# Gate path of the mixer: two-row gate matmul and tanh, then a spread to all partitions through a DRAM bounce on the SP queue

A Trainium2 kernel in raw Bass, reviewed for correctness before it was run.

## The reference

~~~python
import numpy as np
import jax
import jax.numpy as jnp
def _softmax(x, axis=-1):
    return jax.nn.softmax(x, axis=axis)
def _gelu(x):
    return jax.nn.gelu(x, approximate=True)
def _silu(x):
    return jax.nn.silu(x)
def _sigmoid(x):
    return jax.nn.sigmoid(x)
def _layernorm(x, axis=-1, eps=1e-05):
    m = jnp.mean(x, axis=axis, keepdims=True)
    v = jnp.var(x, axis=axis, keepdims=True)
    return (x - m) / jnp.sqrt(v + eps)
def _scatter_add(tgt, idx, src, axis=0):
    return tgt.at[idx].add(src)
def _segment_sum(src, seg, n):
    return jax.ops.segment_sum(src, seg, n)
kernel_name = 'mk_prb_d1_jaxref_r8_c88366'
def setup_inputs(seed: int=0):
    np.random.seed(seed)
    _w = jnp.asarray
    def _L0_attn_setup():
        import jax, jax.numpy as jnp
        import numpy as np
        import math
        H = 128
        S = 16
        K = 4
        INNER = 2 * H
        BATCH, L = (2, 512)
        def _linrec_combine(c1, c2):
            a1, b1 = c1
            a2, b2 = c2
            return (a1 * a2, a2 * b1 + b2)
        key = jax.random.key(seed)
        ks = jax.random.split(key, 8)
        x = jax.random.normal(ks[0], (BATCH, L, H), dtype=jnp.float32)
        W_in = jax.random.normal(ks[1], (2 * INNER, H), dtype=jnp.float32) * 0.02
        conv_w = jax.random.normal(ks[2], (INNER, 1, K), dtype=jnp.float32) * 0.1
        conv_b = jnp.zeros((INNER,), dtype=jnp.float32)
        W_x = jax.random.normal(ks[3], (2 * S + INNER, INNER), dtype=jnp.float32) * 0.02
        W_dt = jax.random.normal(ks[4], (INNER, INNER), dtype=jnp.float32) * 0.02
        u = jax.random.uniform(ks[5], (INNER,), dtype=jnp.float32)
        b_dt = jnp.exp(u * (math.log(0.1) - math.log(0.001)) + math.log(0.001))
        A_log = jnp.log(jnp.broadcast_to(jnp.arange(1, S + 1, dtype=jnp.float32), (INNER, S)))
        D = jnp.ones((INNER,), dtype=jnp.float32)
        W_out = jax.random.normal(ks[6], (H, INNER), dtype=jnp.float32) * 0.02
        return {'x': x, 'W_in': W_in, 'conv_w': conv_w, 'conv_b': conv_b, 'W_x': W_x, 'W_dt': W_dt, 'b_dt': b_dt, 'A_log': A_log, 'D': D, 'W_out': W_out}
    _L0_attn_in = _L0_attn_setup()
    def _L0_ffn_setup():
        import jax, jax.numpy as jnp
        import numpy as np
        B, S, D = (4, 256, 128)
        E, H, TOP_K = (8, 256, 2)
        key = jax.random.key(seed)
        k_x, k_g, k_w1, k_w2, k_w3 = jax.random.split(key, 5)
        s_d = 1.0 / np.sqrt(D)
        s_h = 1.0 / np.sqrt(H)
        return {'x': jax.random.normal(k_x, (B, S, D), dtype=jnp.float32), 'w_gate': jax.random.normal(k_g, (D, E), dtype=jnp.float32) * s_d, 'w1': jax.random.normal(k_w1, (E, D, H), dtype=jnp.float32) * s_d, 'w3': jax.random.normal(k_w3, (E, D, H), dtype=jnp.float32) * s_d, 'w2': jax.random.normal(k_w2, (E, H, D), dtype=jnp.float32) * s_h}
    _L0_ffn_in = _L0_ffn_setup()
    _d = {'L0_attn_x': _L0_attn_in['x'], 'L0_attn_W_in': _L0_attn_in['W_in'], 'L0_attn_conv_w': _L0_attn_in['conv_w'], 'L0_attn_conv_b': _L0_attn_in['conv_b'], 'L0_attn_W_x': _L0_attn_in['W_x'], 'L0_attn_W_dt': _L0_attn_in['W_dt'], 'L0_attn_b_dt': _L0_attn_in['b_dt'], 'L0_attn_A_log': _L0_attn_in['A_log'], 'L0_attn_D': _L0_attn_in['D'], 'L0_attn_W_out': _L0_attn_in['W_out'], 'L0_ffn_w_gate': _L0_ffn_in['w_gate'], 'L0_ffn_w1': _L0_ffn_in['w1'], 'L0_ffn_w3': _L0_ffn_in['w3'], 'L0_ffn_w2': _L0_ffn_in['w2']}
    _x0 = _d['L0_attn_x']
    _d['L0_attn_x'] = jax.random.normal(jax.random.fold_in(jax.random.key(seed), 1), (32, 256, 128), dtype=_x0.dtype)
    del _x0
    return _d
def reference(L0_attn_x, L0_attn_W_in, L0_attn_conv_w, L0_attn_conv_b, L0_attn_W_x, L0_attn_W_dt, L0_attn_b_dt, L0_attn_A_log, L0_attn_D, L0_attn_W_out, L0_ffn_w_gate, L0_ffn_w1, L0_ffn_w3, L0_ffn_w2):
    def _L0_attn_ref(x, W_in, conv_w, conv_b, W_x, W_dt, b_dt, A_log, D, W_out):
        import jax, jax.numpy as jnp
        import numpy as np
        import math
        H = 128
        S = 16
        K = 4
        INNER = 2 * H
        BATCH, L = (2, 512)
        def _linrec_combine(c1, c2):
            a1, b1 = c1
            a2, b2 = c2
            return (a1 * a2, a2 * b1 + b2)
        xz = jnp.einsum('blh,ih->bli', x, W_in)
        x_proj, z = jnp.split(xz, 2, axis=-1)
        xc = jnp.transpose(x_proj, (0, 2, 1))
        xc = jax.lax.conv_general_dilated(xc, conv_w, window_strides=(1,), padding=[(K - 1, 0)], dimension_numbers=('NCH', 'OIH', 'NCH'), feature_group_count=INNER)
        xc = xc + conv_b[None, :, None]
        x_conv = jax.nn.silu(jnp.transpose(xc, (0, 2, 1)))
        x_ssm = jnp.einsum('bli,oi->blo', x_conv, W_x)
        Bm = x_ssm[..., :S]
        Cm = x_ssm[..., S:2 * S]
        dt_in = x_ssm[..., 2 * S:]
        dt = jax.nn.softplus(jnp.einsum('bli,oi->blo', dt_in, W_dt) + b_dt)
        alpha = jax.nn.sigmoid(dt * 0.1)
        B_gate = jax.nn.sigmoid(jnp.mean(Bm, axis=-1, keepdims=True))
        gated = (1.0 - alpha) * B_gate * x_conv
        alpha_c = jnp.clip(alpha, 0.01, 0.99)
        _, h = jax.lax.associative_scan(_linrec_combine, (alpha_c, gated), axis=1)
        C_gate = jax.nn.sigmoid(jnp.mean(Cm, axis=-1, keepdims=True))
        y = h * C_gate + D * x_conv
        y = y * jax.nn.silu(z)
        out = jnp.einsum('bli,hi->blh', y, W_out)
        return out
    def _L0_ffn_ref(x, w_gate, w1, w3, w2):
        import jax, jax.numpy as jnp
        import numpy as np
        B, S, D = (4, 256, 128)
        E, H, TOP_K = (8, 256, 2)
        bsz, seq_len, embed_dim = x.shape
        xt = x.reshape(-1, embed_dim)
        T = xt.shape[0]
        logits = xt @ w_gate
        top_logits, sel = jax.lax.top_k(logits, TOP_K)
        probs = jax.nn.softmax(top_logits, axis=-1).astype(x.dtype)
        h = jax.nn.silu(jnp.einsum('td,edh->eth', xt, w1)) * jnp.einsum('td,edh->eth', xt, w3)
        y = jnp.einsum('eth,ehd->etd', h, w2)
        t_idx = jnp.arange(T)
        yk = y[sel.T, t_idx[None, :], :]
        out = jnp.einsum('ktd,tk->td', yk, probs)
        return out.reshape(bsz, seq_len, embed_dim)
    x = L0_attn_x
    xn = _layernorm(x, axis=-1)
    x = x + _L0_attn_ref(xn, L0_attn_W_in, L0_attn_conv_w, L0_attn_conv_b, L0_attn_W_x, L0_attn_W_dt, L0_attn_b_dt, L0_attn_A_log, L0_attn_D, L0_attn_W_out) + _L0_ffn_ref(xn, L0_ffn_w_gate, L0_ffn_w1, L0_ffn_w3, L0_ffn_w2)
    return x
_drawn_inputs = setup_inputs
def setup_inputs(seed=0):
    import zlib
    import numpy as np
    out = dict(_drawn_inputs(seed))
    spreads = {'L0_attn_conv_b': (0.0, 0.8), 'L0_attn_D': (1.0, 0.6)}
    factors = {'L0_attn_W_in': 8.0,
     'L0_attn_conv_w': 8.0,
     'L0_attn_W_x': 8.0,
     'L0_attn_W_dt': 8.0,
     'L0_attn_b_dt': 8.0,
     'L0_attn_W_out': 8.0}
    for name, (base, spread) in spreads.items():
        noise = np.random.default_rng([zlib.crc32(name.encode()), seed]).standard_normal(out[name].shape)
        drawn = base * np.exp(spread * noise) if base else spread * noise
        out[name] = jnp.asarray(drawn.astype(out[name].dtype))
    for name, factor in factors.items():
        out[name] = (out[name] * factor).astype(out[name].dtype)
    return out
~~~

## The kernel before

This version passed the check below.

Parts that the change does not touch are left out, as marked.

~~~python
import concourse.bass as bass
from concourse import mybir
from contextlib import ExitStack
F32 = mybir.dt.float32
F32R = mybir.dt.float32r
I32 = mybir.dt.int32
U32 = mybir.dt.uint32
ALU = mybir.AluOpType
ACT = mybir.ActivationFunctionType
AX_X = mybir.AxisListType.X
P = 128
BATCH, SEQ, D = 32, 256, 128
TOKENS = BATCH * SEQ
TILES = TOKENS // P
GROUP = 512
GROUPS = TOKENS // GROUP
GT = GROUP // P
SPG = GROUP // SEQ
INNER, STATE, TAPS = 256, 16, 4
HALVES = INNER // P
EXPERTS, HID, TOP_K = 8, 256, 2
SLOTS = 512
PAIRS = TOKENS * TOP_K
SUB = SLOTS // 2
FULL = PAIRS // SLOTS - 1
MIXED = EXPERTS // 2
MOE_TILES = FULL + MIXED + 1
HALF = MOE_TILES - 1
ENTRIES = FULL + 2 * MIXED + 1
BINS = 2 * EXPERTS
STEPS_T = TOKENS // SUB
NONE = 1000.0
EPS = 1e-5
QUARTERS = 4
FILLED = 16 * 2 * GT
QT = TILES // QUARTERS
OWN, SHARE, HOME = D, D + 2, D + 4
ROW = D + 5
STEPS_A = 12
EXP_CAP = 40.0
SLOT3 = 3
REGION = TOKENS + SLOTS
CHUNKS = ((0, 1), (1, 3))
CHOICES = ((0, 1), (1, 2), (3, 1))
ROWS_V = (13,)
ROWS_P = (1, 3, 5, 6, 9, 11, 14)
ROWS_A = tuple(g for g in range(GROUPS) if g not in ROWS_V + ROWS_P)
BLOCK = 2 * GT
BLOCKS = TILES // BLOCK
STORED = (STEPS_A - 2) // 2
SUMS = ((6, 7), (0, 1, 2, 3, 4, 5))
EARLY = (6, 7)
STORES = (5, 6)
OUTS = 8
CHAIN = 7
TABLES_AT = 78
def block_kernel(nc, x, W_in, conv_w, conv_b, W_x, W_dt, b_dt, A_log, D_skip, W_out,
                 w_gate, w1, w3, w2, out):
    xs_dram = nc.dram_tensor("moe_in", (EXPERTS * REGION, ROW), F32, kind="Internal").ap()
    yt_dram = nc.dram_tensor("moe_out", (PAIRS, D), F32, kind="Internal").ap()
    ctx = ExitStack()
    with ctx:
        def sb(name, shape, dt=F32):
            return ctx.enter_context(nc.sbuf_tensor(name, shape, dt))
        def pb(name):
            return ctx.enter_context(nc.psum_tensor(name, [P, 2 * GROUP], F32))
        def sem(name):
            return ctx.enter_context(nc.semaphore(name))
        xacc = sb("xacc", [P, TILES, D])
        xnT = sb("xnT", [P, TOKENS])
        xn = sb("xn", [P, TILES * ROW])
        xn_row = xn[:, :].rearrange("p (t r) -> p t r", r=ROW)
        WinT = sb("WinT", [P, 2 * INNER])
        Wc = sb("Wc", [P, HALVES, INNER])
        WgB = sb("WgB", [P, 4, P])
        WoT = sb("WoT", [P, HALVES, D])
        cw = sb("cw", [P, HALVES, TAPS])
        cb = sb("cb", [P, HALVES])
        bdt = sb("bdt", [P, HALVES])
        dsk = sb("dsk", [P, HALVES])
        dsk8 = sb("dsk8", [P, HALVES])
        wg = sb("wg", [P, EXPERTS])
        ident = sb("ident", [P, P])
        slot_u = sb("slot_u", [P, TOP_K, TILES], U32)
        eid_i = sb("eid_i", [P, ENTRIES], I32)
        src_i = sb("src_i", [P, ENTRIES], I32)
        dst_u = sb("dst_u", [P, MOE_TILES, GT], U32)
        pad_i = sb("pad_i", [P, EXPERTS], I32)
        nbdt = sb("nbdt", [P, HALVES])
# ... lines 90 to 95 left out
        slot_p = sb("slot_p", [P, 2, GT])
        acc = sb("acc", [P, HALVES, GROUP])
        xc = sb("xc", [P, SLOT3, HALVES, GROUP])
        sz = sb("sz", [P, SLOT3, HALVES, GROUP])
        ebuf = sb("ebuf", [P, HALVES, GROUP])
        th = sb("th", [P, HALVES, GROUP])
        al = sb("al", [P, HALVES, GROUP])
        gbuf = sb("gbuf", [P, HALVES, GROUP])
        hbuf = sb("hbuf", [P, HALVES, GROUP])
        Wtap = sb("Wtap", [P, TAPS, P])
        y2 = sb("y2", [P, HALVES, GROUP])
        thg = sb("thg", [P, SLOT3, 2, GROUP])
        whi = sb("whi", [P, 2, 2 * HID], F32R)
        wlo = sb("wlo", [P, 2, 2 * HID], F32R)
        whix = sb("whix", [P, 2 * HID], F32R)
        wlox = sb("wlox", [P, 2 * HID], F32R)
        xhi = sb("xhi", [P, 2, SLOTS], F32R)
        xlo = sb("xlo", [P, 2, SLOTS], F32R)
        def in_xn(at, n):
            return xn[:, at:at + n]
        spent = OUTS * GROUP
        w13 = [xnT[:, spent + 512 * b:spent + 512 * (b + 1)] for b in range(2)]
        w2b = [xnT[:, spent + 1024 + 256 * b:spent + 1024 + 256 * (b + 1)] for b in range(2)]
        xs = [in_xn(1536 + GT * ROW * b, GT * ROW).rearrange("p (j r) -> p j r", j=GT) for b in range(2)]
        sil = in_xn(2600, 1024)
# ... lines 121 to 163 left out
        L = je(hbuf[:, 0, :])
# ... lines 165 to 181 left out
        PA, PB, PC, PD = pb("PA"), pb("PB"), pb("PC"), pb("PD")
# ... lines 183 to 218 left out
        s_cv = sem("s_cv")
        s_xc = sem("s_xc")
        s_sz = sem("s_sz")
        s_u = sem("s_u")
        s_g = sem("s_g")
        s_abs = sem("s_abs")
        s_exp = sem("s_exp")
        s_ln = sem("s_ln")
        s_dt = sem("s_dt")
        s_th = sem("s_th")
        s_al = sem("s_al")
        s_thg = sem("s_thg")
        s_ch = sem("s_ch")
        s_y2 = sem("s_y2")
        s_out = sem("s_out")
        s_add = sem("s_add")
        s_w13 = [sem(f"s_w13_{b}") for b in range(2)]
        s_w2 = [sem(f"s_w2_{b}") for b in range(2)]
        s_xs = [sem(f"s_xs_{b}") for b in range(2)]
        s_ys = [sem(f"s_ys_{b}") for b in range(OUTS)]
        s_w13x = [sem(f"s_w13x_{m}") for m in range(MIXED)]
        s_w2x = [sem(f"s_w2x_{m}") for m in range(MIXED)]
        s_whi = sem("s_whi")
        s_wlo = sem("s_wlo")
        s_whix = sem("s_whix")
# ... lines 244 to 251 left out
        s_y = sem("s_y")
        s_yc = sem("s_yc")
        s_mine = sem("s_mine")
        s_part = sem("s_part")
# ... lines 256 to 293 left out
        def slots(t):
            return SUB if isinstance(t, int) and t == HALF else SLOTS
        def halves(ap, t):
            n = slots(t)
            return ap if n == SLOTS else ap.rearrange("p (c s) -> p c s", c=HALVES)[:, :, 0:n]
# ... lines 299 to 301 left out
        def _(sp):
# ... lines 303 to 330 left out
            def load_rows(t, b):
# ... lines 332 to 335 left out
                sp.dma_start(xs[b],
                             xs_dram[bass.ds(row, SLOTS), :].rearrange("(j p) d -> p j d", p=P)).then_inc(s_xs[b], 16)
            def load_up_last(t, b):
                at = FULL + 2 * (t - FULL) if t >= FULL else t
# ... lines 340 to 347 left out
                for h in range(parts):
                    row = entry(src_i, at + h, EXPERTS * REGION - SLOTS)
                    if h == 0:
                        sp.wait_ge(s_T, t - 1)
                        sp.wait_ge(s_part, t - 1)
                        sp.wait_ge(s_dst, t - 1)
                    sp.dma_start(xs[b][:, h * (n // P):(h + 1) * (n // P), :],
                                 xs_dram[bass.ds(row, n), :].rearrange("(j p) d -> p j d", p=P)).then_inc(s_xs[b], 16)
                return e
            def load_down_last(t, b, e):
                sp.wait_ge(s_y, t - 1)
                sp.dma_start(w2b[b].rearrange("p (o k d) -> p o k d", o=1, k=HALVES),
                             w2[bass.ds(e, 1)].rearrange("e (k p) d -> p e k d", p=P)).then_inc(s_w2[b], 16)
            def load_down(t, b):
                e = entry(eid_i, t, EXPERTS - 1)
                sp.wait_ge(s_y, t - 1)
                sp.dma_start(w2b[b].rearrange("p (o k d) -> p o k d", o=1, k=HALVES),
                             w2[bass.ds(e, 1)].rearrange("e (k p) d -> p e k d", p=P)).then_inc(s_w2[b], 16)
            sp.wait_ge(s_eid, 1)
            sp.wait_ge(s_zrow, 1)
            for e in range(EXPERTS):
                row = entry(pad_i, e, EXPERTS * REGION - SLOTS)
                sp.dma_start(xs_dram[bass.ds(row, SLOTS), :].rearrange("(j p) d -> p j d", p=P),
                             zrow[:, :, :].broadcast_to([P, GT, ROW])).then_inc(s_fill, 16)
            sp.wait_ge(s_fill, 16 * EXPERTS)
            def store_base(k):
                sp.wait_ge(s_add, 2 * k + 3)
                at = slice(k * BLOCK, (k + 1) * BLOCK)
                sp.dma_start(out_t[:, at], xacc[:, at]).then_inc(s_base, 16)
            for k in range(STORED - 1):
                store_base(k)
            sp.wait_ge(s_xp, 12)
            sp.wait_ge(s_z, 12)
            first = []
            for t in range(2):
                e = entry(eid_i, t, EXPERTS - 1)
                first.append(entry(src_i, t, EXPERTS * REGION - SLOTS))
                dst = w13[t].rearrange("p (a h) -> p a h", a=2)
                sp.dma_start(dst[:, 0, :], w1[bass.ds(e, 1)].rearrange("e d h -> d (e h)")).then_inc(s_w13[t], 16)
                sp.dma_start(dst[:, 1, :], w3[bass.ds(e, 1)].rearrange("e d h -> d (e h)")).then_inc(s_w13[t], 16)
                sp.dma_start(w2b[t].rearrange("p (o k d) -> p o k d", o=1, k=HALVES),
                             w2[bass.ds(e, 1)].rearrange("e (k p) d -> p e k d", p=P)).then_inc(s_w2[t], 16)
            sp.wait_ge(s_scat, 16 * TOP_K * TILES)
# ... lines 391 to 395 left out
            load_rows(3, 1)
            store_base(STORED - 1)
            with sp.Fori(0, (FULL - 4) // 2) as i:
                load_weights(i * 2 + 4, 0)
                load_down(i * 2 + 2, 0)
                load_rows(i * 2 + 4, 0)
                load_weights(i * 2 + 5, 1)
                load_down(i * 2 + 3, 1)
                load_rows(i * 2 + 5, 1)
            t = 2 + (FULL - 4) // 2 * 2
            load_down(t, t % 2)
            held = {t + 2: load_up_last(t + 2, t % 2)}
            load_down(t + 1, (t + 1) % 2)
            for t in range(t + 2, MOE_TILES):
                if t + 1 < MOE_TILES:
                    held[t + 1] = load_up_last(t + 1, (t + 1) % 2)
                load_down_last(t, t % 2, held[t])
            for k in STORES:
                sp.wait_ge(s_got[k], 16 * TOP_K)
                sp.wait_ge(s_add, 2 * k + 3)
                at = slice(k * BLOCK, (k + 1) * BLOCK)
                sp.dma_start(out_t[:, at], xacc[:, at]).then_inc(s_store, 16)
            last = ((TILES - BLOCK, GT), (TILES - GT, 2), (TILES - 2, 2))
            sp.wait_ge(s_got[BLOCKS - 1], 16 * TOP_K)
            for n, (j, jn) in enumerate(last):
                sp.wait_ge(s_add, GROUPS + n)
                sp.dma_start(out_t[:, j:j + jn], xacc[:, j:j + jn]).then_inc(s_store, 16)
            sp.wait_ge(s_store, 16 * (len(STORES) + len(last)))
        @block.gpsimd
        def _(gp):
# ... lines 426 to 434 left out
            gp.iota(iot[:, 320:320 + EXPERTS], [[REGION, EXPERTS]], base=0, channel_multiplier=0).then_inc(s_cst, 1)
            gp.iota(iot[:, 136:136 + STORED * BLOCK], [[TOP_K * P * BLOCK, STORED], [P, BLOCK]], base=0,
                    channel_multiplier=1).then_inc(s_cst, 1)
            gp.iota(iot[:, 136 + STORED * BLOCK:136 + TILES], [[TOP_K * P * BLOCK, BLOCKS - STORED], [1, BLOCK]],
                    base=STORED * TOP_K * P * BLOCK, channel_multiplier=BLOCK).then_inc(s_cst, 1)
            gp.iota(iot[:, 200:201], [[0, 1]], base=PAIRS, channel_multiplier=1).then_inc(s_cst, 1)
            gp.wait_ge(s_cst, 13)
# ... lines 442 to 468 left out
            def follow(i):
# ... lines 470 to 481 left out
                elif i >= 39:
                    gp.wait_ge(s_ch, min(1 + (i - 39) * CHAIN // 9, (STEPS_A - 2) * CHAIN))
            for n, (q0, qn) in enumerate(CHUNKS):
                gp.wait_ge(s_slot, n + 1)
# ... lines 486 to 495 left out
            for t in range(MOE_TILES):
                gp.wait_ge(s_dst, t + 1)
                gp.wait_ge(s_yc, t + 1)
                for j in range(slots(t) // P):
                    if j == 1:
                        gp.wait_ge(s_h1, min(t + 3, MOE_TILES))
                    elif j == 2:
                        gp.wait_ge(s_h3, min(t + 3, MOE_TILES))
                    elif j == 3:
                        gp.wait_ge(s_T, min(t + 4, MOE_TILES))
                    gp.indirect_dma_start(yt_dram, bass.IndirectOffsetOnAxis(ap=dst_u[:, t, j:j + 1], axis=0),
                                          yo[t % OUTS][:, j, :], None, bounds_check=PAIRS - 1, oob_is_err=False).then_inc(s_ys[t % OUTS], 16)
            for b in range(OUTS):
                gp.wait_ge(s_ys[b], 16 * sum(slots(t) // P for t in range(b, MOE_TILES, OUTS)))
            gp.wait_ge(s_base, 16 * STORED)
            for some in SUMS:
                for c in range(TOP_K):
# ... lines 513 to 523 left out
        def _(pe):
# ... lines 525 to 555 left out
            def logits(g):
# ... lines 557 to 560 left out
                for j in range(GT * g, GT * g + GT):
                    at = logits_at(q) + (j - q * QT) * EXPERTS
                    last = pe.matmul(PC[:, at:at + P], xnT[:, j * P:(j + 1) * P],
                                     wg[:, :].unsqueeze(1).broadcast_to([P, P // EXPERTS, EXPERTS]),
                                     start=True, stop=True)
                last.then_inc(s_lg, 1)
            def ranks(n):
                q0, qn = CHUNKS[n]
                pe.wait_ge(s_msk, choices(n))
                m = msk[:, q0 * QT:(q0 + qn) * QT, :].rearrange("p j e -> p (j e)")
                at, to = q0 * QT * EXPERTS, (q0 + qn) * QT * EXPERTS
                pe.matmul(PD[:, at:to], tri, m, start=True, stop=True).then_inc(s_rk, 1)
                pe.matmul(PD[:, 512 + at:512 + to], ones_pp, m, start=True, stop=True).then_inc(s_rk, 1)
            def gates(g, slot, b):
                static = isinstance(g, int)
                if not (static and g < 1):
                    pe.wait_ge(s_thg, g)
                else:
                    pe.wait_ge(s_slot, len(CHUNKS))
                for n in range(2):
                    for k in range(HALVES):
                        last = pe.matmul(PD[:, n * GROUP:(n + 1) * GROUP], WgB[:, n * 2 + k, :],
                                         xc[:, slot, k, :], start=(k == 0), stop=(k == 1))
                last.then_inc(s_g, 1)
            def out(g, slot, b):
                static = isinstance(g, int)
                pe.wait_ge(s_y2, g - 1)
                if b:
                    pe.wait_ge(s_sz, g + 1)
                else:
                    pe.wait_ge(s_add, g - 1)
                for j in range(GT):
                    for k in range(HALVES):
                        last = pe.matmul(PB[:, j * D:(j + 1) * D], y2[:, k, j * P:(j + 1) * P], WoT[:, k, :],
                                         start=(k == 0), stop=(k == 1))
                last.then_inc(s_out, 1)
            def project(g, slot, b):
                static = isinstance(g, int)
                pe.wait_ge(s_xc, g + 1)
                if not (static and g < 1):
                    pe.wait_ge(s_dt, g)
                else:
                    pe.wait_ge(s_lcp, QUARTERS)
                for c_ in range(HALVES):
                    for k in range(HALVES):
                        last = pe.matmul(PC[:, c_ * GROUP:(c_ + 1) * GROUP], Wc[:, k, c_ * P:(c_ + 1) * P],
                                         xc[:, slot, k, :], start=(k == 0), stop=(k == 1))
                last.then_inc(s_u, 1)
            def source(g, at=0, n=GROUP):
# ... lines 610 to 618 left out
            def gated(g):
                for c_ in range(HALVES):
                    last = pe.matmul(PB[:, c_ * GROUP:(c_ + 1) * GROUP],
                                     WinT[:, INNER + c_ * P:INNER + (c_ + 1) * P], source(g), start=True, stop=True)
                last.then_inc(s_z, 1)
            def mix(g, slot, a, b, c, d):
                static = isinstance(g, int)
                if a and not (static and g == STEPS_A):
                    if not (static and g + 1 < 1):
                        pe.wait_ge(s_taps, g + 1)
                    if static and g == 0:
                        pe.wait_ge(s_xc, 1)
                    convolved(g)
                if d:
                    out(g, slot, b)
                if b:
                    project(g, slot, b)
                if a:
                    if not (static and g + 1 < 1):
                        pe.wait_ge(s_sz, g + 1)
                    if d:
                        pe.wait_ge(s_add, g)
                    gated(g)
                if b:
                    if static and g == STEPS_A:
                        pe.wait_ge(s_yc, MOE_TILES)
                    gates(g, slot, b)
            def rows(g, between=None):
                if g in ROWS_P:
                    pe.wait_ge(s_xnp, ROWS_P.index(g) + 1)
                elif g in ROWS_V:
                    pe.wait_ge(s_xn, ROWS_V.index(g) + 1)
                else:
                    pe.wait_ge(s_xna, ROWS_A.index(g) + 1)
                if g >= 2:
                    pe.wait_ge(s_xnT, g - 1)
                for j in range(GT):
                    t = g * GT + j
                    at = (g % 2) * 512 + j * P
# ... lines 658 to 674 left out
            for g in range(11, GROUPS):
                rows(g)
            pe.wait_ge(s_xnT, GROUPS)
            pe.wait_ge(s_wcp, 3)
            convolved(-1)
# ... lines 680 to 694 left out
            def up(t, b, first):
                pe.wait_ge(s_wlo, t + 1)
                pe.wait_ge(s_xhi, t + 1)
                for m, (ps, free, done) in enumerate(((PA, s_sil, s_h1), (PB, s_hid, s_h3))):
                    if not first:
                        pe.wait_ge(free, t)
                    elif m == 0:
                        pe.wait_ge(s_taps, STEPS_A + 1)
                    else:
                        pe.wait_ge(s_sz, STEPS_A + 1)
                        pe.wait_ge(s_add, STEPS_A - 1)
                    out_c = [ps[:, c_ * SLOTS:(c_ + 1) * SLOTS] for c_ in range(HALVES)]
                    w_c = [slice(m * HID + c_ * P, m * HID + (c_ + 1) * P) for c_ in range(HALVES)]
# ... lines 708 to 733 left out
            def down(t, n, b, first):
                mixed = is_mixed(t)
                pe.wait_ge(s_hid, t + 1)
                if mixed:
                    pe.wait_ge(s_w2x[t - FULL], 16)
                pe.wait_ge(s_w2[b], n * 16 + 16)
                if not first:
                    pe.wait_ge(s_yc, t)
                for j in range(slots(t) // P):
                    for k in range(HALVES):
                        last = pe.matmul(PD[:, 512 + j * D:512 + (j + 1) * D],
                                         hid[b][:, k * SLOTS + j * P:k * SLOTS + (j + 1) * P],
                                         (w2x[t - FULL] if mixed and j >= GT // 2 else w2b[b])[:, k * D:(k + 1) * D],
                                         start=(k == 0), stop=(k == 1))
                last.then_inc(s_y, 1)
            pe.wait_ge(s_thg, STEPS_A)
            transp(0, 0, 0, True)
            up(0, 0, True)
            transp(1, 0, 1, False)
            up(1, 1, False)
            transp(2, 1, 0, False)
            down(0, 0, 0, True)
            with pe.Fori(0, (FULL - 4) // 2) as i:
                up(i * 2 + 2, 0, False)
                transp(i * 2 + 3, i + 1, 1, False)
                down(i * 2 + 1, i, 1, False)
                up(i * 2 + 3, 1, False)
                transp(i * 2 + 4, i + 2, 0, False)
                down(i * 2 + 2, i + 1, 0, False)
            for t in range(2 + (FULL - 4) // 2 * 2, MOE_TILES):
                if t < FULL:
                    up(t, t % 2, False)
                else:
                    up_halves(t, t % 2)
                if t + 1 < MOE_TILES:
                    transp(t + 1, (t + 1) // 2, (t + 1) % 2, False)
                down(t - 1, (t - 1) // 2, (t - 1) % 2, False)
            pe.wait_ge(s_sil, MOE_TILES)
            convolved(STEPS_A)
            t = MOE_TILES - 1
            down(t, t // 2, t % 2, False)
            pe.wait_ge(s_hid, MOE_TILES)
            mixer(pe, mix, STEPS_A, GROUPS - 1)
            g = GROUPS - 1
# ... lines 778 to 780 left out
            out(g + 1, (g + 1) % SLOT3, False)
            pe.wait_ge(s_add, GROUPS)
            for h in range(2):
                pe.wait_ge(s_y2, GROUPS + h)
                for j in range(2 * h, 2 * h + 2):
                    at = h * GROUP + j * D
                    for k in range(HALVES):
                        last = pe.matmul(PB[:, at:at + D], y2[:, k, j * P:(j + 1) * P], WoT[:, k, :],
                                         start=(k == 0), stop=(k == 1))
                last.then_inc(s_out, 1)
        @block.scalar
        def _(act):
            act.preload_act_table_set("natural_log_exp_and_others")
            def setup(r):
                act.wait_ge(s_wtp, (0, 3, 1, 2).index(r) + 1)
                if r == 0:
                    act.activation(WinT[:, :], PB[:, 0:512], ACT.Copy).then_inc(s_wcp, 1)
                    act.activation(wdtT, PB[:, 512:1024].rearrange("p (a b) -> p a b", a=2), ACT.Copy).then_inc(s_wcp, 1)
                elif r == 3:
                    act.activation(Wtap[:, :, :], PB[:, 0:512].rearrange("p (a b) -> p a b", a=TAPS),
                                   ACT.Copy).then_inc(s_wcp, 1)
                elif r == 1:
                    act.activation(WoT[:, :, :], PB[:, 0:256].rearrange("p (a b) -> p a b", a=2), ACT.Copy,
                                   scale=-0.125).then_inc(s_wcp, 1)
                    act.activation(WgB[:, :, :], PB[:, 512:1024].rearrange("p (a b) -> p a b", a=4),
                                   ACT.Copy).then_inc(s_wcp, 1)
                else:
                    act.activation(Wc[:, :, :], PB[:, 0:512].rearrange("p (a b) -> p a b", a=2),
                                   ACT.Copy).then_inc(s_wcp, 1)
                    act.activation(dsk8[:, :], dsk[:, :], ACT.Copy, scale=-8.0).then_inc(s_wcp, 1)
                    act.activation(nbdt[:, :], bdt[:, :], ACT.Copy, scale=-1.0).then_inc(s_wcp, 1)
                    act.activation(bdt05[:, :], bdt[:, :], ACT.Copy, scale=0.05).then_inc(s_wcp, 1)
            def softmax_exp(n):
                q0, qn = CHUNKS[n]
                J = slice(q0 * QT, (q0 + qn) * QT)
                act.wait_ge(s_dlt, choices(n))
                act.activation(den[:, J], dlt[:, J], ACT.Exp).then_inc(s_edl, 1)
            def normalise(g):
                q = g * GT // QT
                act.wait_ge(s_shift, q + 1)
                for t in range(g * GT, (g + 1) * GT):
                    at = slice(t - q * QT, t - q * QT + 1)
                    last = act.activation(xn_row[:, t, 0:D], xacc[:, t, :], ACT.Identity,
                                          bias=shift[:, q, at], scale=rstd[:, q, at])
                last.then_inc(s_xna, 1)
            def root(q):
                act.wait_ge(s_var, q + 1)
                act.activation(lnv[:, q], var[:, q], ACT.Ln).then_inc(s_lnv, 1)
                act.wait_ge(s_lnv, q + 1)
                act.activation(rst[:, q], lnv[:, q], ACT.Exp, scale=-0.5).then_inc(s_std, 1)
            def take(g):
                act.wait_ge(s_xt, g + 1)
# ... lines 833 to 868 left out
            act.activation(acc[:, 0, SEQ:GROUP], PA[:, SEQ:GROUP], ACT.Identity,
                           bias=cb[:, 0:1], scale=cw[:, 0, TAPS - 1:TAPS]).then_inc(s_tap0, 1)
            setup(1)
            softmax_exp(1)
# ... lines 873 to 878 left out
            act.wait_ge(s_z, 1)
            act.activation(sz[:, 0].rearrange("p a b -> p (a b)"), PB[:, :], ACT.Silu).then_inc(s_sz, 1)
            def mix(g, slot, a, b, c, d, held=False):
                static = isinstance(g, int)
                nxt = (slot + 1) % SLOT3
                def conv():
# ... lines 885 to 890 left out
                    if not (static and g < 2):
                        act.wait_ge(s_ch, g * CHAIN - CHAIN)
                    act.activation(xc[:, nxt, 0, 0:SEQ], PA[:, 0:SEQ], ACT.Silu, bias=cb[:, 0:1])
                    act.activation(acc[:, 0, SEQ:GROUP], PA[:, SEQ:GROUP], ACT.Identity,
                                   bias=cb[:, 0:1], scale=cw[:, 0, TAPS - 1:TAPS]).then_inc(s_tap0, 1)
                def decay():
                    act.wait_ge(s_dt, g)
                    if not (static and g < 2):
                        act.wait_ge(s_ch, g * CHAIN - 2 * CHAIN + 1)
                    for c_ in range(HALVES):
                        last = act.activation(th[:, c_, :], ebuf[:, c_, :], ACT.Tanh, scale=0.05,
                                              bias=bdt05[:, c_:c_ + 1])
                    last.then_inc(s_th, 1)
                    act.wait_ge(s_th, g)
                    if not (static and g < 2):
                        act.wait_ge(s_ch, g * CHAIN - 2 * CHAIN + 5)
                    act.activation(al[:, :, :], th[:, :, :], ACT.Copy, bias=0.5, scale=0.5).then_inc(s_al, 1)
                if c and static and g == STEPS_A:
                    decay()
                if a:
                    conv()
                if c and not (static and g == STEPS_A):
                    decay()
                if b:
                    act.preload_act_table_set("natural_log_exp_and_others")
                    act.wait_ge(s_u, g + 1)
                    if not (static and g < 1):
                        act.wait_ge(s_th, g)
                    for c_ in range(HALVES):
                        last = act.activation(ebuf[:, c_, :], PC[:, c_ * GROUP:(c_ + 1) * GROUP], ACT.Abs,
                                              bias=bdt[:, c_:c_ + 1])
                    last.then_inc(s_abs, 1)
                    act.wait_ge(s_abs, g + 1)
                    act.activation(ebuf[:, :, :], ebuf[:, :, :], ACT.Exp, scale=-1.0).then_inc(s_exp, 1)
                    act.wait_ge(s_exp, g + 1)
                    act.activation(ebuf[:, :, :], ebuf[:, :, :], ACT.Ln, bias=1.0).then_inc(s_ln, 1)
                    act.preload_act_table_set("silu_and_others")
                if a and not held:
                    act.wait_ge(s_z, g + 2)
                    act.activation(sz[:, nxt].rearrange("p a b -> p (a b)"), PB[:, :], ACT.Silu).then_inc(s_sz, 1)
                if b:
                    act.wait_ge(s_g, g + 1)
                    act.activation(thg[:, slot].rearrange("p a b -> p (a b)"), PD[:, :], ACT.Tanh,
                                   scale=0.5).then_inc(s_thg, 1)
                if a and not held:
                    act.wait_ge(s_taps, g + 2)
                    act.activation(xc[:, nxt].rearrange("p a b -> p (a b)")[:, SEQ:2 * GROUP], flat(acc[:, :, :])[:, SEQ:2 * GROUP],
                                   ACT.Silu).then_inc(s_xc, 1)
            mixer(act, mix, 0, 1)
            act.wait_ge(s_tab, 1)
            mixer(act, mix, 1, STEPS_A - 1)
            def round_w(t, n, b, first):
                act.wait_ge(s_w13[b], n * 32 + 32)
                if not first:
                    act.wait_ge(s_h3, t - 1)
                act.activation(whi[:, b, :], w13[b], ACT.Copy).then_inc(s_whi, 1)
# ... lines 947 to 963 left out
            def round_x(t, b):
                act.wait_ge(s_T, t + 1)
                act.activation(xhi[:, b, 0:slots(t)], PD[:, 0:slots(t)], ACT.Copy).then_inc(s_xhi, 1)
            def gate(t, first):
                act.wait_ge(s_h1, t + 1)
# ... lines 969 to 983 left out
            act.wait_ge(s_z, held + 2)
            act.activation(sz[:, STEPS_A % SLOT3].rearrange("p a b -> p (a b)"), PB[:, :], ACT.Silu).then_inc(s_sz, 1)
            round_w(1, 0, 1, True)
            act.wait_ge(s_taps, held + 2)
# ... lines 988 to 1010 left out
        def _(ve):
# ... lines 1012 to 1031 left out
            def factors(q):
# ... lines 1033 to 1036 left out
                ve.scalar_tensor_tensor(shift[:, q], mv[:, q, :, 0], -1.0, rstd[:, q],
                                        ALU.mult, ALU.mult).then_inc(s_shift, 1)
            def scale(g):
                q = g * GT // QT
                ve.wait_ge(s_shift, q + 1)
# ... lines 1042 to 1090 left out
            def chain(g, slot, part):
                prv = (slot + 2) % SLOT3
                gates = thg[:, prv]
                def step(ins):
                    ins.then_inc(s_ch, 1)
                def after(n):
                    ve.wait_ge(s_ch, g * CHAIN - CHAIN + n)
                if part == 0:
                    ve.wait_ge(s_th, g)
                    step(ve.scalar_tensor_tensor(gbuf[:, :, :], th[:, :, :], -1.0, xc[:, prv], ALU.add, ALU.mult))
                    ve.wait_ge(s_al, g)
                    step(ve.tensor_scalar(al[:, :, :], al[:, :, :], 0.01, 0.99, ALU.max, ALU.min))
                elif part == 1:
                    after(2)
                    step(ve.memset(al[:, :, :].rearrange("p a (s l) -> p a s l", s=SPG)[:, :, :, 0], 0.0))
                    ve.wait_ge(s_thg, g)
                    step(ve.scalar_tensor_tensor(gbuf[:, :, :], gates[:, 0:1, :].broadcast_to([P, HALVES, GROUP]), 1.0,
                                                 gbuf[:, :, :], ALU.add, ALU.mult))
                elif part == 2:
                    after(4)
                    for c_ in range(HALVES):
                        last = ve.tensor_tensor_scan(hbuf[:, c_, :], al[:, c_, :], gbuf[:, c_, :], 0.0, ALU.mult, ALU.add)
                    step(last)
                elif part == 3:
                    after(5)
                    step(ve.scalar_tensor_tensor(hbuf[:, :, :], gates[:, 1:2, :].broadcast_to([P, HALVES, GROUP]), 1.0,
                                                 hbuf[:, :, :], ALU.add, ALU.mult))
                else:
                    after(6)
                    for c_ in range(HALVES):
                        last = ve.scalar_tensor_tensor(hbuf[:, c_, :], xc[:, prv, c_, :], dsk8[:, c_:c_ + 1],
                                                       hbuf[:, c_, :], ALU.mult, ALU.add)
                    step(last)
# ... lines 1124 to 1189 left out
            H = QT // 2
# ... lines 1191 to 1259 left out
            def low(t, b, first):
                ve.wait_ge(s_xhi, t + 1)
                if not first:
                    ve.wait_ge(s_h3, t - 1)
                ve.tensor_tensor(xlo[:, b, 0:slots(t)], PD[:, 0:slots(t)], xhi[:, b, 0:slots(t)].bitcast(F32), ALU.subtract).then_inc(s_xlo, 1)
            def glu(t, b, first):
                ve.wait_ge(s_h3, t + 1)
                ve.wait_ge(s_sil, t + 1)
                if not first:
                    ve.wait_ge(s_y, t - 1)
                ve.tensor_tensor(halves(hid[b], t), halves(sil, t), halves(PB[:, :], t), ALU.mult).then_inc(s_hid, 1)
            def low_w(t, b, first):
                ve.wait_ge(s_whi, t + 1)
# ... lines 1273 to 1282 left out
            def match(t, n, b, first):
# ... lines 1284 to 1287 left out
                if is_mixed(t):
                    at = FULL + 2 * (t - FULL)
                    for h in range(2):
                        J = slice(h * (GT // 2), (h + 1) * (GT // 2))
# ... lines 1292 to 1310 left out
            def sum_p(t, b, first):
                ve.wait_ge(s_part, t + 1)
                if not first:
                    ve.wait_ge(s_yc, t - 1)
                n = slots(t) // P
                ve.reduce_sum(slot_p[:, b, 0:n], part[:, 0:n, :], AX_X).then_inc(s_ps, 1)
            def scale_y(t, b, ring, used):
# ... lines 1318 to 1322 left out
                ve.tensor_tensor(yo[ring][:, 0:n, :], PD[:, 512:512 + n * D].rearrange("p (j d) -> p j d", j=n),
                                 slot_p[:, b, 0:n].unsqueeze(2).broadcast_to([P, n, D]), ALU.mult).then_inc(s_yc, 1)
            def tile_step_v(t, n, b, ring, used, early=False, last=False):
                if not last:
# ... lines 1327 to 1413 left out
            for h in range(2):
                ve.wait_ge(s_out, GROUPS + 1 + h)
                ve.wait_ge(s_got[BLOCKS - 1], 16 * TOP_K)
                at = slice(TILES - GT + 2 * h, TILES - GT + 2 * h + 2)
                ve.tensor_tensor(xacc[:, at, :], PB[:, h * (GROUP + 2 * D):h * (GROUP + 2 * D) + 2 * D].rearrange("p (j d) -> p j d", j=2),
                                 xacc[:, at, :], ALU.add).then_inc(s_add, 1)
_INS = ['L0_attn_x', 'L0_attn_W_in', 'L0_attn_conv_w', 'L0_attn_conv_b', 'L0_attn_W_x', 'L0_attn_W_dt',
        'L0_attn_b_dt', 'L0_attn_A_log', 'L0_attn_D', 'L0_attn_W_out', 'L0_ffn_w_gate', 'L0_ffn_w1',
        'L0_ffn_w3', 'L0_ffn_w2']
_OUTS = [((BATCH, SEQ, D), 'float32')]
def kernel(**inputs):
# ... lines 1425 to 1430 left out
    for name in _INS:
        a = _np.ascontiguousarray(inputs[name])
        arrays[f"in_{name}_dram"] = a
        args.append(nc.dram_tensor(f"in_{name}_dram", a.shape, _mybir.dt.from_np(a.dtype), kind="ExternalInput").ap())
    for i, (shape, dtype) in enumerate(_OUTS):
        dt = _mybir.dt.from_np(_np.dtype(dtype))
        args.append(nc.dram_tensor(f"out_{i}_dram", shape, dt, kind="ExternalOutput").ap())
# ... lines 1438 to 1441 left out
~~~

## The change

The B and C gates hold the same value on every partition, so the change computes them once, as two rows, instead of on all 128 partitions. `WgR` replaces the broadcast weight `WgB`. PE makes one two-matmul group per step into `PD[0:2, 0:GROUP]`, and ScalarE runs tanh on a `[2, GROUP]` tile. SP writes that tile to a three-row DRAM buffer and reads it back with a partition broadcast into the three-slot `thg` ring. This should take work off PE and ScalarE, and the base stores are interleaved with the new SP transfers.

~~~diff
--- before.py
+++ after.py
@@ -56,8 +56,9 @@
 TABLES_AT = 78
 def block_kernel(nc, x, W_in, conv_w, conv_b, W_x, W_dt, b_dt, A_log, D_skip, W_out,
                  w_gate, w1, w3, w2, out):
     xs_dram = nc.dram_tensor("moe_in", (EXPERTS * REGION, ROW), F32, kind="Internal").ap()
+    gt_dram = nc.dram_tensor("gate_rows", [SLOT3, 2 * GROUP], F32).ap()
     yt_dram = nc.dram_tensor("moe_out", (PAIRS, D), F32, kind="Internal").ap()
     ctx = ExitStack()
     with ctx:
         def sb(name, shape, dt=F32):
@@ -71,9 +72,9 @@
         xn = sb("xn", [P, TILES * ROW])
         xn_row = xn[:, :].rearrange("p (t r) -> p t r", r=ROW)
         WinT = sb("WinT", [P, 2 * INNER])
         Wc = sb("Wc", [P, HALVES, INNER])
-        WgB = sb("WgB", [P, 4, P])
+        WgR = sb("WgR", [P, HALVES, 2])
         WoT = sb("WoT", [P, HALVES, D])
         cw = sb("cw", [P, HALVES, TAPS])
         cb = sb("cb", [P, HALVES])
         bdt = sb("bdt", [P, HALVES])
@@ -104,8 +105,9 @@
         hbuf = sb("hbuf", [P, HALVES, GROUP])
         Wtap = sb("Wtap", [P, TAPS, P])
         y2 = sb("y2", [P, HALVES, GROUP])
         thg = sb("thg", [P, SLOT3, 2, GROUP])
+        gt = sb("gt", [2, GROUP])
         whi = sb("whi", [P, 2, 2 * HID], F32R)
         wlo = sb("wlo", [P, 2, 2 * HID], F32R)
         whix = sb("whix", [P, 2 * HID], F32R)
         wlox = sb("wlox", [P, 2 * HID], F32R)
@@ -227,8 +229,10 @@
         s_dt = sem("s_dt")
         s_th = sem("s_th")
         s_al = sem("s_al")
         s_thg = sem("s_thg")
+        s_gt = sem("s_gt")
+        s_gw = sem("s_gw")
         s_ch = sem("s_ch")
         s_y2 = sem("s_y2")
         s_out = sem("s_out")
         s_add = sem("s_add")
@@ -362,8 +366,18 @@
                 e = entry(eid_i, t, EXPERTS - 1)
                 sp.wait_ge(s_y, t - 1)
                 sp.dma_start(w2b[b].rearrange("p (o k d) -> p o k d", o=1, k=HALVES),
                              w2[bass.ds(e, 1)].rearrange("e (k p) d -> p e k d", p=P)).then_inc(s_w2[b], 16)
+            def spread_gates(g):
+                sp.wait_ge(s_gt, g + 1)
+                if g >= 3:
+                    sp.wait_ge(s_thg, (g - 2) * 16)
+                    sp.wait_ge(s_ch, (g - 3) * CHAIN + 6)
+                row = gt_dram[g % SLOT3:g % SLOT3 + 1, :]
+                sp.dma_start(row.rearrange("o (n l) -> (o n) l", n=2), gt[:, :]).then_inc(s_gw, 16)
+                sp.wait_ge(s_gw, (g + 1) * 16)
+                sp.dma_start(thg[:, g % SLOT3].rearrange("p n l -> p (n l)"),
+                             row.broadcast_to([P, 2 * GROUP])).then_inc(s_thg, 16)
             sp.wait_ge(s_eid, 1)
             sp.wait_ge(s_zrow, 1)
             for e in range(EXPERTS):
                 row = entry(pad_i, e, EXPERTS * REGION - SLOTS)
@@ -373,10 +387,12 @@
             def store_base(k):
                 sp.wait_ge(s_add, 2 * k + 3)
                 at = slice(k * BLOCK, (k + 1) * BLOCK)
                 sp.dma_start(out_t[:, at], xacc[:, at]).then_inc(s_base, 16)
-            for k in range(STORED - 1):
-                store_base(k)
+            for g in range(STEPS_A):
+                if g >= 4 and g % 2 == 0 and g // 2 - 2 < STORED - 1:
+                    store_base(g // 2 - 2)
+                spread_gates(g)
             sp.wait_ge(s_xp, 12)
             sp.wait_ge(s_z, 12)
             first = []
             for t in range(2):
@@ -409,8 +425,10 @@
             for t in range(t + 2, MOE_TILES):
                 if t + 1 < MOE_TILES:
                     held[t + 1] = load_up_last(t + 1, (t + 1) % 2)
                 load_down_last(t, t % 2, held[t])
+            for g in range(STEPS_A, GROUPS):
+                spread_gates(g)
             for k in STORES:
                 sp.wait_ge(s_got[k], 16 * TOP_K)
                 sp.wait_ge(s_add, 2 * k + 3)
                 at = slice(k * BLOCK, (k + 1) * BLOCK)
@@ -573,15 +591,13 @@
                 pe.matmul(PD[:, 512 + at:512 + to], ones_pp, m, start=True, stop=True).then_inc(s_rk, 1)
             def gates(g, slot, b):
                 static = isinstance(g, int)
                 if not (static and g < 1):
-                    pe.wait_ge(s_thg, g)
+                    pe.wait_ge(s_gt, g)
                 else:
                     pe.wait_ge(s_slot, len(CHUNKS))
-                for n in range(2):
-                    for k in range(HALVES):
-                        last = pe.matmul(PD[:, n * GROUP:(n + 1) * GROUP], WgB[:, n * 2 + k, :],
-                                         xc[:, slot, k, :], start=(k == 0), stop=(k == 1))
+                for k in range(HALVES):
+                    last = pe.matmul(PD[0:2, 0:GROUP], WgR[:, k, :], xc[:, slot, k, :], start=(k == 0), stop=(k == 1))
                 last.then_inc(s_g, 1)
             def out(g, slot, b):
                 static = isinstance(g, int)
                 pe.wait_ge(s_y2, g - 1)
@@ -632,18 +648,17 @@
                 if d:
                     out(g, slot, b)
                 if b:
                     project(g, slot, b)
+                    if static and g == STEPS_A:
+                        pe.wait_ge(s_yc, MOE_TILES)
+                    gates(g, slot, b)
                 if a:
                     if not (static and g + 1 < 1):
                         pe.wait_ge(s_sz, g + 1)
                     if d:
                         pe.wait_ge(s_add, g)
                     gated(g)
-                if b:
-                    if static and g == STEPS_A:
-                        pe.wait_ge(s_yc, MOE_TILES)
-                    gates(g, slot, b)
             def rows(g, between=None):
                 if g in ROWS_P:
                     pe.wait_ge(s_xnp, ROWS_P.index(g) + 1)
                 elif g in ROWS_V:
@@ -745,9 +760,9 @@
                                          hid[b][:, k * SLOTS + j * P:k * SLOTS + (j + 1) * P],
                                          (w2x[t - FULL] if mixed and j >= GT // 2 else w2b[b])[:, k * D:(k + 1) * D],
                                          start=(k == 0), stop=(k == 1))
                 last.then_inc(s_y, 1)
-            pe.wait_ge(s_thg, STEPS_A)
+            pe.wait_ge(s_gt, STEPS_A)
             transp(0, 0, 0, True)
             up(0, 0, True)
             transp(1, 0, 1, False)
             up(1, 1, False)
@@ -801,9 +816,9 @@
                                    ACT.Copy).then_inc(s_wcp, 1)
                 elif r == 1:
                     act.activation(WoT[:, :, :], PB[:, 0:256].rearrange("p (a b) -> p a b", a=2), ACT.Copy,
                                    scale=-0.125).then_inc(s_wcp, 1)
-                    act.activation(WgB[:, :, :], PB[:, 512:1024].rearrange("p (a b) -> p a b", a=4),
+                    act.activation(WgR[:, :, :], PB[:, 512:1024].rearrange("p (n k b) -> p k n b", n=2, k=HALVES)[:, :, :, 0],
                                    ACT.Copy).then_inc(s_wcp, 1)
                 else:
                     act.activation(Wc[:, :, :], PB[:, 0:512].rearrange("p (a b) -> p a b", a=2),
                                    ACT.Copy).then_inc(s_wcp, 1)
@@ -924,15 +939,16 @@
                     act.activation(ebuf[:, :, :], ebuf[:, :, :], ACT.Exp, scale=-1.0).then_inc(s_exp, 1)
                     act.wait_ge(s_exp, g + 1)
                     act.activation(ebuf[:, :, :], ebuf[:, :, :], ACT.Ln, bias=1.0).then_inc(s_ln, 1)
                     act.preload_act_table_set("silu_and_others")
+                if b:
+                    act.wait_ge(s_g, g + 1)
+                    if not (static and g < 1):
+                        act.wait_ge(s_gw, g * 16)
+                    act.activation(gt[:, :], PD[0:2, 0:GROUP], ACT.Tanh, scale=0.5).then_inc(s_gt, 1)
                 if a and not held:
                     act.wait_ge(s_z, g + 2)
                     act.activation(sz[:, nxt].rearrange("p a b -> p (a b)"), PB[:, :], ACT.Silu).then_inc(s_sz, 1)
-                if b:
-                    act.wait_ge(s_g, g + 1)
-                    act.activation(thg[:, slot].rearrange("p a b -> p (a b)"), PD[:, :], ACT.Tanh,
-                                   scale=0.5).then_inc(s_thg, 1)
                 if a and not held:
                     act.wait_ge(s_taps, g + 2)
                     act.activation(xc[:, nxt].rearrange("p a b -> p (a b)")[:, SEQ:2 * GROUP], flat(acc[:, :, :])[:, SEQ:2 * GROUP],
                                    ACT.Silu).then_inc(s_xc, 1)
@@ -1102,9 +1118,9 @@
                     step(ve.tensor_scalar(al[:, :, :], al[:, :, :], 0.01, 0.99, ALU.max, ALU.min))
                 elif part == 1:
                     after(2)
                     step(ve.memset(al[:, :, :].rearrange("p a (s l) -> p a s l", s=SPG)[:, :, :, 0], 0.0))
-                    ve.wait_ge(s_thg, g)
+                    ve.wait_ge(s_thg, g * 16)
                     step(ve.scalar_tensor_tensor(gbuf[:, :, :], gates[:, 0:1, :].broadcast_to([P, HALVES, GROUP]), 1.0,
                                                  gbuf[:, :, :], ALU.add, ALU.mult))
                 elif part == 2:
                     after(4)
~~~

## The check

The check is the build for the chip, then a run in the instruction-level simulator with its race detector on. The run must end, and the outputs must be finite and agree with the reference within bounds. The ways it can end:

A. it passes
B. a data race: two accesses to the same memory (SBUF, PSUM or DRAM) that nothing orders, a PSUM bank conflict among them
C. a semaphore race: a wait that different increments can meet, or an increment or clear that is not ordered with a wait and can change what the wait sees
D. deadlock or hang: instructions wait on each other for ever, whether the build finds the cycle, the simulator stops, or the run times out
E. NaN or inf turns up in an output or on the way
F. wrong values: finite, but they differ from the reference by more than the check allows
G. a read of memory that was never written or still holds another tile's data, or an access out of bounds
H. the build refuses the kernel: no space, an operand or instruction that the hardware rules do not allow, or a check of the builder such as low-precision accumulation
I. the chip stops the program with an error

## The review, before the run

**`s_thg`, the least trusted place.** It used to count one ScalarE increment per step. Now every broadcast DMA adds 16 to the same semaphore, for three ring slots. VectorE waits `ve.wait_ge(s_thg, g * 16)` in `chain(g)`, meaning DMAs 0..g-1 have landed. That holds only if DMA g cannot be in flight before DMA g-1 has landed.

- DMA g needs `s_gt >= g+1`, so it follows tanh(g).
- In `mix(g)`, ScalarE has waited `s_ch >= g * CHAIN - CHAIN`, which covers the chain for data g-2. That chain waited `(g-1)*16`, which covers DMAs 0..g-2.
- The visible PE waits before `gates(g)` are `s_taps >= g+1`, `s_y2 >= g-1`, `s_sz >= g+1`, `s_xc >= g+1`, `s_dt >= g` and `s_gt >= g`. None of them needs `chain(g)` part 1.
- On SP, `spread_gates(g)` waits only `s_thg >= (g-2)*16`.

So nothing orders DMA g-1's completion before DMA g's issue. With g = 5, VectorE waits for 80. DMA 4 should supply counts 65 to 80, but DMA 5 may already be adding to the same counter.

The Trainium skill's DMA page ("Why a DMA increments its semaphore by 16 and not by 1") says that two in-flight DMAs sharing a semaphore can satisfy a wait early, and asks for one semaphore per in-flight slot. The visible older code follows this: `s_w13[b]`, `s_xs[b]`, `s_ys[b]` and `s_got[k]`, with only final-total waits on `s_base` and `s_store`. Timing probably hides the overlap, but a happens-before detector need not accept that.

**SP order.** `spread_gates(0)` sits behind `s_eid`, `s_zrow` and `s_fill`. If the producer of `s_eid` ran after `chain(1)`, SP and VectorE would block each other. The Pool loop is paced by `s_ch`, and the producer is not shown. The ScalarE `s_tab` wait after `mix(0)` suggests the tables finish early, but does not prove it.

`store_base(k)` before g = 2k+4 needs `s_add >= g-1`. That is data g-3, whose gates are already out, so this is safe. Weight loads now follow tanh(11). This is safe if `round_w(0)` comes after the held `mix(11)`, as the visible tail suggests.

**`gt`.** ScalarE writes it after `s_gw >= g*16`. SP reads it after `s_gt >= g+1`. Each gate write is waited on before the next, so `s_gw` is unambiguous.

**`gt_dram`.** The write and the broadcast read of one step are separated by `sp.wait_ge(s_gw, (g + 1) * 16)`. Row reuse is three steps later.

**`thg` reuse.** Data d is last read at `s_ch = 7d+6`. SP waits `(g-3) * CHAIN + 6`, which is exact.

**`PD`.** `gates(g)` waits `s_gt >= g`, so the previous tanh has read it. Step 0 waits `s_slot`, step 12 waits `s_yc >= MOE_TILES`, and the expert phase waits `s_gt >= STEPS_A`. All are safe.

**PE and ScalarE reorder.** `gates` moves before `gated` on PE, and tanh moves before the `sz` Silu on ScalarE. The orders agree, and no visible wait closes a cycle.

**Shapes.** The `p (n k b) -> p k n b` view with b = 0 matches the old `n * 2 + k` index. The matmul is [128,2] by [128,512] into [2,512], one bank. `row` rearranges to [2,512] and broadcasts to [128,1024].

**Space.** `gt` takes 2 KiB per partition, about what `WgB` returned. `gt_dram` omits `kind`, a small build risk.

**Numerics and initialisation.** The products and the 0.5 tanh scale are unchanged. Every byte of `gt`, `gt_dram` and `thg` is written before use.

Chances: A 0.25, B 0.06, C 0.37, D 0.24, E 0.01, F 0.02, G 0.01, H 0.03, I 0.01.

Forecast: C

## The result

The version failed with a semaphore race.

~~~text
SemaphoreRace: SP (I-190) increments semaphore 150:s_thg from 16 to 32 and is not ordered after DVE (I-4402)'s wait for it >= 16, which can be met by SP (I-186) (incremented it to 16) and also by this update: on hardware the wait may pass after either.
~~~

## The repair

A later version passed the same check. Against the failing version:

~~~diff
--- before.py
+++ after.py
@@ -51,19 +51,19 @@
 SUMS = ((6, 7), (0, 1, 2, 3, 4, 5))
 EARLY = (6, 7)
 STORES = (5, 6)
 OUTS = 8
 CHAIN = 7
 TABLES_AT = 78
 def block_kernel(nc, x, W_in, conv_w, conv_b, W_x, W_dt, b_dt, A_log, D_skip, W_out,
                  w_gate, w1, w3, w2, out):
     xs_dram = nc.dram_tensor("moe_in", (EXPERTS * REGION, ROW), F32, kind="Internal").ap()
-    gt_dram = nc.dram_tensor("gate_rows", [SLOT3, 2 * GROUP], F32).ap()
+    gt_dram = nc.dram_tensor("gate_rows", (SLOT3, 2 * GROUP), F32, kind="Internal").ap()
     yt_dram = nc.dram_tensor("moe_out", (PAIRS, D), F32, kind="Internal").ap()
     ctx = ExitStack()
     with ctx:
         def sb(name, shape, dt=F32):
             return ctx.enter_context(nc.sbuf_tensor(name, shape, dt))
         def pb(name):
             return ctx.enter_context(nc.psum_tensor(name, [P, 2 * GROUP], F32))
         def sem(name):
             return ctx.enter_context(nc.semaphore(name))
@@ -363,20 +363,21 @@
                 sp.dma_start(w2b[b].rearrange("p (o k d) -> p o k d", o=1, k=HALVES),
                              w2[bass.ds(e, 1)].rearrange("e (k p) d -> p e k d", p=P)).then_inc(s_w2[b], 16)
             def load_down(t, b):
                 e = entry(eid_i, t, EXPERTS - 1)
                 sp.wait_ge(s_y, t - 1)
                 sp.dma_start(w2b[b].rearrange("p (o k d) -> p o k d", o=1, k=HALVES),
                              w2[bass.ds(e, 1)].rearrange("e (k p) d -> p e k d", p=P)).then_inc(s_w2[b], 16)
             def spread_gates(g):
                 sp.wait_ge(s_gt, g + 1)
+                if g >= 1:
+                    sp.wait_ge(s_thg, g * 16)
                 if g >= 3:
-                    sp.wait_ge(s_thg, (g - 2) * 16)
                     sp.wait_ge(s_ch, (g - 3) * CHAIN + 6)
                 row = gt_dram[g % SLOT3:g % SLOT3 + 1, :]
                 sp.dma_start(row.rearrange("o (n l) -> (o n) l", n=2), gt[:, :]).then_inc(s_gw, 16)
                 sp.wait_ge(s_gw, (g + 1) * 16)
                 sp.dma_start(thg[:, g % SLOT3].rearrange("p n l -> p (n l)"),
                              row.broadcast_to([P, 2 * GROUP])).then_inc(s_thg, 16)
             sp.wait_ge(s_eid, 1)
             sp.wait_ge(s_zrow, 1)
             for e in range(EXPERTS):
~~~

## Which parts matter

Each of these was run through the same check:

- only the part of the repair at lines 60 to 60 (from `gt_dram = nc.dram_tensor("gate_rows", [SLOT3, 2 * GROUP], F32).ap()`) of the failing version: failed with a semaphore race, as before
- only the part of the repair at lines 372 to 373 (from `if g >= 3:`) of the failing version: passed the check

## Why

**The fault.** The second DMA in `spread_gates(g)` writes one slot of the `thg` ring and ends in `.then_inc(s_thg, 16)`. All slots share this one semaphore. VectorE reads the count in `chain`, part 1, with `ve.wait_ge(s_thg, g * 16)`, meaning "broadcasts 0 to g-1 have landed". That reading holds only if broadcast g cannot add to the count before broadcast g-1 has finished adding its 16.

**The trips in the message.** Only `spread_gates` increments `s_thg`. The step from 0 to 16 is therefore trip 0 (I-186), and the step from 16 to 32 is trip 1 (I-190). The distance agrees: trip 1 issues a wait on `s_gt`, the DRAM write, a wait on `s_gw` and the broadcast, which makes four instructions. No `store_base` falls between the two trips, since those begin at g = 4. A VectorE wait for 16 is the one in `chain` with g = 1.

**What orders trip 1 after trip 0.**

- SP issues broadcast 0 and goes on without waiting for it.
- `sp.wait_ge(s_gt, g + 1)` waits for tanh(1). That tanh waits `act.wait_ge(s_gw, g * 16)`, which proves that the DRAM write of trip 0 landed. It says nothing of broadcast 0, which SP issues after that write.
- `sp.wait_ge(s_gw, (g + 1) * 16)` proves that the DRAM write of trip 1 landed.
- The waits on `s_thg` and `s_ch` stand under `if g >= 3:`, so trip 1 has neither.

So both broadcasts may be in flight while VectorE waits for 16, and increments of either can fill the count. This is what the tool states: the wait "can be met by SP (I-186) (incremented it to 16) and also by this update".

From g = 3 there is a wait, but `(g - 2) * 16` covers only broadcasts 0 to g-3. The ScalarE wait on `s_ch` in `conv`, ahead of tanh(g), reaches back to the chain that waited for broadcasts 0 to g-2. Neither wait covers broadcast g-1, which, trip 12 behind the expert phase aside, may still be in flight when g is issued. By the visible waits trips 3 to 11 and 13 to 15 have the same weakness, though the tool named only the first pair.

Before the change, the ScalarE tanh that wrote `thg` raised `s_thg` by one. Moving the producer to DMAs made completion a matter that program order on the issuing queue no longer settles.

**The repair.** The deciding lines are these:

`if g >= 1:`
`sp.wait_ge(s_thg, g * 16)`

SP now issues broadcast g only after the count shows that broadcasts 0 to g-1 are complete. When I-190's counterpart starts, 16 has already been reached, so only broadcast 0 can have met the wait for 16. The same holds for every later g. The increment need not come after VectorE's wait; it is enough that it comes after the level was reached. This cures the ambiguity and does not merely silence the check.

The removed `(g - 2) * 16` wait is implied by the new one. The kept `s_ch` wait still guards reuse of the slot.

The `kind="Internal"` edit, with its tuple shape, has nothing to do with the fault. Alone it failed with the same race, and the wait edit alone passed.

**Not settled.** The message shows the count going from 16 to 32, so in that run broadcast 0 had reached its full count before broadcast 1 added to it. No run shows stale gate values. A separate semaphore per ring slot, with waits recounted per slot and the `s_ch` wait kept, should also remove the ambiguity; not run. The cost in time of the added SP wait is not shown.

## On a chip

It could do harm on a chip. The Trainium skill's DMA page says that when two DMAs in flight share a semaphore, early engine completions of the later one can let a wait pass before the earlier has landed, and reports stale partitions seen on trn2; here VectorE could read old or unwritten gates in `thg`. How often the two broadcasts would overlap in this kernel is not shown; a DRAM write and its completion wait lie between them.

## The review in hindsight

The forecast was right. The deciding step was to list what broadcast g waits for and find that "nothing orders DMA g-1's completion before DMA g's issue". It then compared the shared `s_thg` with the per-slot semaphores used elsewhere in the kernel.

One detail was loose. The review says that `spread_gates(g)` "waits only `s_thg >= (g-2)*16`" and works the case g = 5. That wait stands under `if g >= 3:`, so trips 1 and 2 have no wait on `s_thg` at all, and the tool named trip 1 against trip 0. Counting from g = 0 would have shown the earliest and plainest instance.

Two of its doubts are closed by the run of the wait edit alone, which passed. The SP order around `s_eid` does not deadlock, and `gt_dram` builds without `kind`.

## What to carry to other kernels

When a compute engine's write to a ring becomes a DMA, check the completion semaphore again, even if every wait is correctly scaled by 16. If one semaphore serves several slots, find the wait that proves DMA g-1 complete before DMA g is issued, and begin the count at the first trips, where guards such as `if g >= 3:` remove waits. A wait on the semaphore of a DMA issued ahead of the broadcast, such as the DRAM write, does not prove that the broadcast landed. Waiting on the issuing queue for the previous full count passed here; the Trainium skill's DMA page recommends one semaphore per in-flight slot.
